# A change to a kernel

A Trainium2 kernel in raw Bass. Each change is traced through the code before it is run; then its result is given, and at the end why.

## The inputs

From the reference program:

~~~python
kernel_name = 'mk_conv_preact_d1_conv_nchw256_r2_aa4662'
_drawn_inputs = setup_inputs
def setup_inputs(seed: int=0):
    np.random.seed(seed)
    _w = jnp.asarray
    def _rec_inputs():
        import jax
        import jax.numpy as jnp
        _gk = jax.random.key(seed)
        x = -8.268e-05 + 0.9999 * jax.random.normal(jax.random.fold_in(_gk, 1), (32, 128, 56, 56), jnp.float32)
        return x
    x = _rec_inputs()
    def _L0_conv_setup():
        import jax, jax.numpy as jnp
        import numpy as np
        EPS = 0.0001
        def _zca_forward(x, weight, bias, groups=16):
            N, C, H, W = x.shape
            G = groups
            c = C // G
            M = N * H * W
            xf = jnp.transpose(x, (1, 0, 2, 3)).reshape(C, M)
            mu = jnp.mean(xf, axis=1, keepdims=True)
            xc = xf - mu
            xg = xc.reshape(G, c, M)
            cov = jnp.einsum('gim,gjm->gij', xg, xg) / M
            cov = cov + EPS * jnp.eye(c, dtype=x.dtype)
            e, v = jnp.linalg.eigh(cov)
            inv_sqrt = jax.lax.rsqrt(e)
            proj = jnp.einsum('gik,gk,gjk->gij', v, inv_sqrt, v)
            xw = jnp.einsum('gij,gjm->gim', proj, xg).reshape(C, M)
            out = xw * weight + bias
            return jnp.transpose(out.reshape(C, N, H, W), (1, 0, 2, 3))
        key = jax.random.key(seed)
        k1, k2 = jax.random.split(key)
        N, C, H, W = (32, 128, 56, 56)
        x = jax.random.normal(k1, (N, C, H, W), dtype=jnp.float32)
        weight = jax.random.uniform(k2, (C, 1), dtype=jnp.float32)
        bias = jnp.zeros((C, 1), dtype=jnp.float32)
        return {'x': x, 'weight': weight, 'bias': bias}
    _L0_conv_all = _L0_conv_setup()
    _L0_conv_in = {k: v for k, v in _L0_conv_all.items() if k in ('weight', 'bias')}
    del _L0_conv_all
    return {'x': x, 'L0_conv_weight': _L0_conv_in['weight'], 'L0_conv_bias': _L0_conv_in['bias']}
def setup_inputs(seed=0):
    import zlib
    import numpy as np
    out = dict(_drawn_inputs(seed))
    spreads = {'L0_conv_bias': (0.0, 0.1)}
    factors = {}
    for name, (base, spread) in spreads.items():
        noise = np.random.default_rng([zlib.crc32(name.encode()), seed]).standard_normal(out[name].shape)
        drawn = base * np.exp(spread * noise) if base else spread * noise
        out[name] = jnp.asarray(drawn.astype(out[name].dtype))
    for name, factor in factors.items():
        out[name] = (out[name] * factor).astype(out[name].dtype)
    return out
~~~

## The kernel

This version passes the check below.

~~~python
from contextlib import ExitStack
import numpy as np
import concourse.bass as bass
from concourse import mybir
ALU = mybir.AluOpType
ACT = mybir.ActivationFunctionType
AX = mybir.AxisListType
F32 = mybir.dt.float32
F16 = mybir.dt.float16
P = 128
N, C, HW = 32, 128, 56 * 56
CG = 8
GROUPS = C // CG
GN = 4
TILES = N * CG // P
SAMPLES = N // TILES
RING = 3
GN_EPS, ZCA_EPS = 1e-5, 1e-4
Y_SCALE = 256.0
TRACE = 8.002
BN = 448
BN_CHUNKS = HW // BN
SPLIT = 784
SPLITS = TILES * HW // SPLIT
LOW = 392
LOWS = TILES * HW // LOW
APPLY = 448
APPLY_CHUNKS = TILES * HW // APPLY
REST = HW % P
QUADS = TILES * (HW // (4 * P)) + 1
QT = HW // (4 * P)
HALF_SLOTS = 28
POLY = [(5.140391, -5.1224), (2.54983, -0.6431659), (2.47836, -0.6337678), (2.319821, -0.6127667),
        (2.036406, -0.5746435), (1.707804, -0.5293551), (1.528766, -0.5040983), (1.500535, -0.5000757)]
ITERS = len(POLY)
HOP_MU, HOP_COV = 0, 1
HOP_M = [None] + [2 * k + 1 for k in range(1, ITERS)]
HOP_YUZ = [2 * k + 2 for k in range(ITERS)]
HOP_T = 2 * ITERS + 1
HOP_V, HOP_ROOT, HOP_TURN = HOP_T + 1, HOP_T + 2, HOP_T + 3
HOPS = HOP_T + 4
READS = HOPS - 1
STAT_OPS = 12
MEAN_OPS = 3
POOL_OPS = 5
TAIL_OPS = 5
HOP_AT = [2] + [3 + k for k in range(1, HOP_TURN)] + [25]
GRAM_READ_AT = 5
STAT_MEAN_AT, STAT_VAR_AT = 13, 15
DVE_LAG = 4
BN_AT = [0, 1, 2, 3, 5, 6, 7, 8, 9, 10, 12, 13, 14, 15]
LOW_AT = [3 + (3 * p) // 2 for p in range(LOWS)]
QUAD_AT = [3 + 2 * q for q in range(QUADS)]
COLS = {}
_at = 0
for _name, _w in (("ident", P), ("avg", P), ("bmask", P), ("ones", P), ("gmask", 64), ("sel", CG),
                  ("e16", 2 * CG), ("expand", P), ("eps", CG), ("eye2", 2 * CG), ("eye15", CG),
                  ("ai", 2 * CG * ITERS)):
    COLS[_name] = (_at, _at + _w)
    _at += _w
CONST_COLS = _at
def constants():
    k = np.zeros((P, CONST_COLS), np.float32)
    p = np.arange(P)
    def put(name, a):
        lo, hi = COLS[name]
        k[:a.shape[0], lo:hi] = a
    put("ident", np.eye(P))
    put("avg", (p[:, None] // GN == p[None] // GN) / GN)
    put("bmask", p[:, None] // CG == p[None] // CG)
    put("ones", np.ones((P, P)))
    ch, part = p // 2, p % 2
    put("gmask", (ch[:, None] // CG == np.arange(64)[None] // CG) * np.where(part == 1, 1.0, 2.0)[:, None]
        / (N * HW * Y_SCALE ** 2))
    put("sel", ch[:, None] % CG == np.arange(CG)[None])
    e = (p[:, None] % CG == np.arange(CG)[None]) / (N * Y_SCALE)
    put("e16", np.concatenate([e, -2.0 * e], 1))
    put("expand", p[None] % CG == np.arange(CG)[:, None])
    eye = np.eye(CG)
    put("eps", eye * (ZCA_EPS / TRACE))
    put("eye2", np.concatenate([eye, eye], 1))
    put("eye15", 1.5 * eye)
    put("ai", np.concatenate([eye * a for a, b in POLY for _ in range(2)], 1))
    return k
def zca_residual(nc: bass.Bass, x: bass.AP, weight: bass.AP, bias: bass.AP, const: bass.AP, out: bass.AP):
    with ExitStack() as ctx:
        def sb(name, shape, dt=F32):
            return ctx.enter_context(nc.sbuf_tensor(name, shape, dt))
        def ps(name, shape, dt=F32):
            return ctx.enter_context(nc.psum_tensor(name, shape, dt))
        def sem(name):
            return ctx.enter_context(nc.semaphore(name))
        x_ring = sb("x_ring", [P, RING, TILES, HW])
        hl_ring = sb("hl_ring", [P, RING, TILES, HW, 2], F16)
        out_buf = sb("out_buf", [P, TILES, HW])
        hl_t = sb("hl_t", [P, 3, 4 * P, 2], F16)
        cst = sb("cst", [P, CONST_COLS])
        wb8 = sb("wb8", [CG, 2, GROUPS])
        wb = sb("wb", [P, GROUPS, 3])
        wb_g = sb("wb_g", [P, 3])
        bn = sb("bn", [P, TILES, BN_CHUNKS, 6])
        mv = sb("mv", [P, RING, TILES, 2])
        dev = sb("dev", [P, RING, TILES])
        var = sb("var", [P, TILES])
        vareps = sb("vareps", [P, TILES])
        root = sb("root", [P, TILES])
        rec = sb("rec", [P, TILES])
        scale = sb("scale", [P, RING, TILES])
        y_mul = sb("y_mul", [P, RING, TILES])
        neg_mean = sb("neg_mean", [P, RING, TILES])
        y_add = sb("y_add", [P, RING, TILES])
        dr = sb("dr", [P, TILES])
        drs = sb("drs", [P, 1])
        e_dr = sb("e_dr", [P, RING, 2 * CG])
        mu = sb("mu", [P, 2 * CG])
        g_masked = sb("g_masked", [P, 64])
        g_red = sb("g_red", [P, CG])
        cov = sb("cov", [CG, CG])
        pp = sb("pp", [CG, 2 * CG])
        yuz = sb("yuz", [CG, 3 * CG])
        tz = sb("tz", [CG, CG])
        res = sb("res", [CG, CG])
        zx = sb("zx", [CG, P])
        rmu = sb("rmu", [P, CG])
        pmu = sb("pmu", [P, 1])
        shift = sb("shift", [P, 1])
        pb = sb("pb", [P, P])
        rw = sb("rw", [P, TILES])
        a_mat = sb("a_mat", [P, TILES, P])
        a_hi = sb("a_hi", [P, RING, TILES, P], F16)
        a_lo = sb("a_lo", [P, RING, TILES, P], F16)
        fin_mul = sb("fin_mul", [P, RING, TILES])
        fin_add = sb("fin_add", [P, RING, TILES])
        ps_apply = ps("ps_apply", [P, 3, 512])
        ps_turn = ps("ps_turn", [P, 2, 512])
        ps_gram = ps("ps_gram", [P, 512])
        ps_small = ps("ps_small", [P, 512])
        ps_stat = ps("ps_stat", [P, 512])
        x_landed = [[sem(f"x_landed_{r}_{s}") for s in range(TILES)] for r in range(RING)]
        out_stored = [sem(f"out_stored_{s}") for s in range(TILES)]
        const_landed = sem("const_landed")
        wb_product = sem("wb_product")
        wb_ready = sem("wb_ready")
        bn_done = sem("bn_done")
        stat_step = sem("stat_step")
        stat_mm = sem("stat_mm")
        root_done = sem("root_done")
        y_ready = sem("y_ready")
        h_ready = sem("h_ready")
        l_ready = sem("l_ready")
        turned = sem("turned")
        turn_copied = sem("turn_copied")
        gram_done = sem("gram_done")
        gram_masked = sem("gram_masked")
        gram_reduced = sem("gram_reduced")
        solve_mm = sem("solve_mm")
        solve_read = sem("solve_read")
        cov_copied = sem("cov_copied")
        res_copied = sem("res_copied")
        tail_step = sem("tail_step")
        a_hi_ready = sem("a_hi_ready")
        a_lo_ready = sem("a_lo_ready")
        applied = sem("applied")
        out_ready = sem("out_ready")
        mean_step = sem("mean_step")
        pool_tail = sem("pool_tail")
        passed = sem("passed")
        x_dram = x.rearrange("(s n) (g c) h w -> g s n c (h w)", s=TILES, c=CG)
        out_dram = out.rearrange("(s n) (g c) h w -> g s n c (h w)", s=TILES, c=CG)
        def k_(name, rows=P):
            lo, hi = COLS[name]
            return cst[0:rows, lo:hi]
        ai = k_("ai", CG)
        s_mu = ps_small[:, 0:16]
        s_cov = ps_small[0:CG, 16:24]
        s_mm = ps_small[0:CG, 24:40]
        s_yuz = ps_small[0:CG, 56:80]
        s_t = ps_small[0:CG, 80:88]
        s_v = ps_small[0:CG, 88:96]
        s_zx = ps_small[0:CG, 96:224]
        s_root = ps_small[:, 224:232]
        s_mean = ps_stat[:, 0:2]
        s_var = ps_stat[:, 2:4]
        s_turn = ps_small[:, 256:512]
        s_wb = ps_small[:, 128:160]
        def wait_apart(eng, semaphore, value):
            eng.wait_ge(semaphore, value)
            eng.sem_inc(passed, 1)
        def ring_of(g, slot, c):
            return (APPLY_CHUNKS * slot + c) % 3
        def in_step(lo, i, hi=GROUPS):
            return not isinstance(i, int) or lo <= i < hi
        def pipeline(eng, step, first, loop_lo, loop_hi, last):
            for i in range(first, loop_lo):
                step(i, i % RING, (i + 1) // RING)
            with eng.Fori(0, (loop_hi - loop_lo) // RING) as trip:
                for u in range(RING):
                    step(trip * RING + (loop_lo + u), (loop_lo + u) % RING, trip + (loop_lo + u + 1) // RING)
            for i in range(loop_hi, last + 1):
                step(i, i % RING, (i + 1) // RING)
        FULL_LO, FULL_HI = 3, 3 + RING * 4
        LAST = GROUPS + 1
        assert FULL_HI + 1 <= GROUPS
        block = ctx.enter_context(nc.Block())
        @block.sync
        def _(sp):
            def load(g, slot, s):
                sp.dma_start(x_ring[:, slot, s, :], x_dram[g, s]).then_inc(x_landed[slot][s], 16)
            for s in range(TILES):
                load(0, 0, s)
            sp.dma_start(cst[:], const).then_inc(const_landed, 16)
            with nc.allow_non_contiguous_dma(reason="256 channel scalars, once"):
                sp.dma_start(wb8[:, 0, :], weight.rearrange("(g j) o -> j (g o)", j=CG)).then_inc(const_landed, 16)
                sp.dma_start(wb8[:, 1, :], bias.rearrange("(g j) o -> j (g o)", j=CG)).then_inc(const_landed, 16)
            for g in range(1, RING):
                for s in range(TILES):
                    load(g, g, s)
            def step(i, slot, visit):
                for s in range(TILES):
                    if in_step(0, i, GROUPS - RING):
                        sp.wait_ge(l_ready, LOWS * i + LOWS // TILES * (s + 1))
                        load(i + RING, slot, s)
                    if in_step(2, i, GROUPS + 2):
                        sp.wait_ge(out_ready, APPLY_CHUNKS * (i - 2) + APPLY_CHUNKS // TILES * (s + 1))
                        sp.dma_start(out_dram[i - 2, s], out_buf[:, s, :]).then_inc(out_stored[s], 16)
            pipeline(sp, step, 0, FULL_LO, FULL_LO + RING * 3, LAST)
            for s in range(TILES):
                sp.wait_ge(out_stored[s], 16 * GROUPS)
        @block.gpsimd
        def _(pool):
            def split(g, slot):
                wait_apart(pool, stat_step, STAT_OPS * (g + 1))
                for a in range(SPLITS + 1):
                    if a < SPLITS:
                        if a % (SPLITS // TILES) == 0 and (not isinstance(g, int) or g >= RING):
                            tiles = a // (SPLITS // TILES) + 1
                            wait_apart(pool, applied, APPLY_CHUNKS * (g - RING) + APPLY_CHUNKS // TILES * tiles)
                        y, h, by, plus = piece(slot, a)
                        nc.gpsimd.tensor_scalar(h, y, by, plus, ALU.mult, ALU.add).then_inc(h_ready, 1)
                    if a > 0:
                        y, h, by, plus = piece(slot, a - 1)
                        wait_apart(pool, h_ready, SPLITS * g + a)
                        nc.gpsimd.tensor_scalar(y, y, by, plus, ALU.mult, ALU.add).then_inc(y_ready, 1)
                    if a < MEAN_OPS:
                        mean_of_channels(g, slot, a)
                    if a == MEAN_OPS and in_step(0, g - 1):
                        tail_begin(g - 1, (slot - 1) % RING)
            def piece(slot, a):
                s, b = divmod(a, SPLITS // TILES)
                px = slice(b * SPLIT, (b + 1) * SPLIT)
                return (x_ring[:, slot, s, px], hl_ring[:, slot, s, px, 1],
                        y_mul[:, slot, s:s + 1], y_add[:, slot, s:s + 1])
            def mean_of_channels(g, slot, a):
                if a > 0:
                    wait_apart(pool, mean_step, MEAN_OPS * g + a)
                if a == 0:
                    ins = nc.gpsimd.tensor_tensor(dr[:], dev[:, slot], y_mul[:, slot], ALU.mult)
                if a == 1:
                    ins = nc.gpsimd.tensor_tensor(drs[:], dr[:, 0:1], dr[:, 1:2], ALU.add)
                if a == 2:
                    ins = nc.gpsimd.tensor_scalar(e_dr[:, slot], k_("e16"), drs[:, 0:1], None, ALU.mult)
                ins.then_inc(mean_step, 1)
            def tail_begin(g, slot):
                nc.gpsimd.tensor_copy(wb_g[:], wb[:, bass.ds(g, 1), :].rearrange("p a b -> p (a b)")).then_inc(pool_tail, 1)
                wait_apart(pool, pool_tail, POOL_OPS * g + 1)
                nc.gpsimd.tensor_scalar(rw[:], y_mul[:, slot], wb_g[:, 1:2], None, ALU.mult).then_inc(pool_tail, 1)
                nc.gpsimd.tensor_scalar(fin_mul[:, slot], scale[:, slot], 1.0, None, ALU.mult).then_inc(pool_tail, 1)
            def tail_end(g, slot):
                wait_apart(pool, tail_step, TAIL_OPS * (g + 1))
                nc.gpsimd.tensor_scalar(shift[:], pmu[:], wb_g[:, 0:1], wb_g[:, 2:3],
                                        ALU.mult, ALU.add).then_inc(pool_tail, 1)
                wait_apart(pool, pool_tail, POOL_OPS * g + 4)
                nc.gpsimd.tensor_scalar(fin_add[:, slot], neg_mean[:, slot], -1.0, shift[:, 0:1],
                                        ALU.mult, ALU.add).then_inc(pool_tail, 1)
            pool.wait_ge(wb_ready, 1)
            pool.wait_ge(const_landed, 48)
            def step(i, slot, visit):
                if in_step(0, i):
                    split(i, slot)
                elif in_step(0, i - 1):
                    tail_begin(i - 1, (slot - 1) % RING)
                if in_step(0, i - 1):
                    tail_end(i - 1, (slot - 1) % RING)
            pipeline(pool, step, -1, FULL_LO, FULL_HI, LAST)
        @block.vector
        def _(dve):
            def stats_rows(g, slot):
                wait_apart(dve, bn_done, TILES * BN_CHUNKS * (g + 1))
                for s in range(TILES):
                    nc.vector.bn_aggr(mv[:, slot, s, :], bn[:, s].rearrange("p b k -> p (b k)")).then_inc(stat_step, 1)
            def stats_mean(g, slot):
                dve.wait_ge(stat_mm, 2 * g + 1)
                nc.vector.tensor_tensor(dev[:, slot], mv[:, slot, :, 0], s_mean, ALU.subtract).then_inc(stat_step, 1)
                dve.wait_ge(stat_step, STAT_OPS * g + 3)
                for s in range(TILES):
                    d = dev[:, slot, s:s + 1]
                    nc.vector.scalar_tensor_tensor(out=var[:, s:s + 1], in0=d, scalar=d, in1=mv[:, slot, s, 1:2],
                                                   op0=ALU.mult, op1=ALU.add).then_inc(stat_step, 1)
                nc.vector.tensor_tensor(neg_mean[:, slot], dev[:, slot], mv[:, slot, :, 0],
                                        ALU.subtract).then_inc(stat_step, 1)
            def stats_var(g, slot):
                dve.wait_ge(stat_mm, 2 * g + 2)
                nc.vector.tensor_scalar(vareps[:], s_var, GN_EPS, 0.25 / Y_SCALE ** 2,
                                        ALU.add, ALU.mult).then_inc(stat_step, 1)
            def stats_end(g, slot, part):
                if part == 0:
                    dve.wait_ge(root_done, g + 1)
                    nc.vector.reciprocal(rec[:], root[:]).then_inc(stat_step, 1)
                if part == 1:
                    dve.wait_ge(stat_step, STAT_OPS * g + 8)
                    for s in range(TILES):
                        nc.vector.scalar_tensor_tensor(out=scale[:, slot, s:s + 1], in0=vareps[:, s:s + 1],
                                                       scalar=rec[:, s:s + 1], in1=root[:, s:s + 1],
                                                       op0=ALU.mult, op1=ALU.add).then_inc(stat_step, 1)
                if part == 2:
                    dve.wait_ge(stat_step, STAT_OPS * g + 10)
                    nc.vector.reciprocal(y_mul[:, slot], scale[:, slot]).then_inc(stat_step, 1)
                    dve.wait_ge(stat_step, STAT_OPS * g + 11)
                    nc.vector.tensor_tensor(y_add[:, slot], neg_mean[:, slot], y_mul[:, slot],
                                            ALU.mult).then_inc(stat_step, 1)
            def low_part(g, slot, p):
                if p % (LOWS // SPLITS) == 0:
                    dve.wait_ge(y_ready, SPLITS * g + p // (LOWS // SPLITS) + 1)
                s, b = divmod(p, LOWS // TILES)
                px = slice(b * LOW, (b + 1) * LOW)
                hl = hl_ring[:, slot, s, px]
                nc.vector.tensor_tensor(hl[:, :, 0], x_ring[:, slot, s, px], hl[:, :, 1],
                                        ALU.subtract).then_inc(l_ready, 1)
            def gram_masked_blocks(g):
                dve.wait_ge(gram_done, QUADS * (g + 1))
                nc.vector.tensor_tensor(g_masked[:], ps_gram[:, 0:64], k_("gmask"),
                                        ALU.mult).then_inc(gram_masked, 1)
            def gram_sum(g):
                dve.wait_ge(gram_masked, g + 1)
                nc.vector.tensor_reduce(g_red[:], g_masked[:].rearrange("p (n i) -> p i n", i=CG),
                                        AX.X, ALU.add).then_inc(gram_reduced, 1)
            def read_hop(g, slot, k):
                if k == HOP_COV:
                    dve.wait_ge(solve_mm, HOPS * g + k + 1)
                    nc.vector.scalar_tensor_tensor(out=cov[:], in0=s_cov, scalar=0.5 / TRACE, in1=k_("eps", CG),
                                                   op0=ALU.mult, op1=ALU.add).then_inc(cov_copied, 1)
                    dve.wait_ge(cov_copied, g + 1)
                    twice = cov[:].unsqueeze(1).broadcast_to([CG, 2, CG])
                    nc.vector.tensor_copy(yuz[:, 0:2 * CG].rearrange("p (a b) -> p a b", a=2), twice)
                    nc.vector.tensor_copy(yuz[:, 2 * CG:], k_("eye2", CG)[:, 0:CG])
                    nc.vector.scalar_tensor_tensor(out=pp[:].rearrange("p (a b) -> p a b", a=2), in0=twice,
                                                   scalar=POLY[0][1],
                                                   in1=ai[:, 0:2 * CG].rearrange("p (a b) -> p a b", a=2),
                                                   op0=ALU.mult, op1=ALU.add).then_inc(solve_read, 1)
                if k in HOP_M[1:]:
                    it = HOP_M.index(k)
                    dve.wait_ge(solve_mm, HOPS * g + k + 1)
                    nc.vector.scalar_tensor_tensor(out=pp[:], in0=s_mm, scalar=POLY[it][1],
                                                   in1=ai[:, 2 * CG * it:2 * CG * (it + 1)],
                                                   op0=ALU.mult, op1=ALU.add).then_inc(solve_read, 1)
                if k == HOP_V:
                    dve.wait_ge(solve_mm, HOPS * g + k + 1)
                    nc.vector.scalar_tensor_tensor(out=res[:], in0=s_v, scalar=-0.5, in1=k_("eye15", CG),
                                                   op0=ALU.mult, op1=ALU.add).then_inc(res_copied, 1)
                if k == HOP_ROOT:
                    dve.wait_ge(solve_mm, HOPS * g + k + 1)
                    nc.vector.tensor_tensor(pb[:].rearrange("p (n c) -> p n c", c=CG),
                                            s_root.unsqueeze(1).broadcast_to([P, SAMPLES, CG]),
                                            k_("bmask").rearrange("p (n c) -> p n c", c=CG),
                                            ALU.mult).then_inc(tail_step, 1)
                    nc.vector.tensor_tensor(rmu[:], s_root, mu[:, 0:CG], ALU.mult).then_inc(tail_step, 1)
                    dve.wait_ge(pool_tail, POOL_OPS * g + 2)
                    dve.wait_ge(tail_step, TAIL_OPS * g + 2)
                    for s in range(TILES):
                        nc.vector.scalar_tensor_tensor(out=a_mat[:, s], in0=pb[:], scalar=rw[:, s:s + 1],
                                                       in1=k_("ident"), op0=ALU.mult,
                                                       op1=ALU.add).then_inc(tail_step, 1)
                    nc.vector.tensor_reduce(pmu[:], rmu[:], AX.X, ALU.add).then_inc(tail_step, 1)
                if k == HOP_TURN:
                    dve.wait_ge(a_hi_ready, g + 1)
                    nc.vector.tensor_tensor(a_lo[:, slot].rearrange("p s c -> p (s c)"), s_turn,
                                            a_hi[:, slot].rearrange("p s c -> p (s c)"),
                                            ALU.subtract).then_inc(solve_read, 1)
            dve.wait_ge(wb_product, 1)
            nc.vector.tensor_scalar(wb[:, :, 0], s_wb[:, 0:GROUPS], -1.0 / TRACE ** 0.5, None, ALU.mult)
            nc.vector.tensor_scalar(wb[:, :, 1], s_wb[:, 0:GROUPS], 1.0 / (Y_SCALE * TRACE ** 0.5), None, ALU.mult)
            nc.vector.tensor_copy(wb[:, :, 2], s_wb[:, GROUPS:2 * GROUPS]).then_inc(wb_ready, 1)
            dve.wait_ge(wb_ready, 1)
            def step(i, slot, visit):
                nslot = (slot + 1) % RING
                for j in range(HALF_SLOTS):
                    if j - DVE_LAG in HOP_AT and in_step(0, i - 1):
                        read_hop(i - 1, (slot - 1) % RING, HOP_AT.index(j - DVE_LAG))
                    elif j - DVE_LAG + HALF_SLOTS in HOP_AT and in_step(0, i - 2):
                        read_hop(i - 2, (slot - 2) % RING, HOP_AT.index(j - DVE_LAG + HALF_SLOTS))
                    if in_step(0, i - 1):
                        if j == GRAM_READ_AT:
                            gram_masked_blocks(i - 1)
                        if j == GRAM_READ_AT + 1:
                            gram_sum(i - 1)
                    if j in LOW_AT and in_step(0, i):
                        low_part(i, slot, LOW_AT.index(j))
                    if j in BN_AT and in_step(0, i + 1):
                        s, b = divmod(BN_AT.index(j), BN_CHUNKS)
                        if b == 0:
                            dve.wait_ge(x_landed[nslot][s], 16 * (visit + 1))
                        nc.vector.bn_stats(bn[:, s, b, :],
                                           x_ring[:, nslot, s, b * BN:(b + 1) * BN]).then_inc(bn_done, 1)
                    if in_step(0, i + 1):
                        if j == STAT_MEAN_AT + DVE_LAG - 1:
                            stats_rows(i + 1, nslot)
                        if j == STAT_MEAN_AT + DVE_LAG + 1:
                            stats_mean(i + 1, nslot)
                        if j == STAT_VAR_AT + DVE_LAG + 1:
                            stats_var(i + 1, nslot)
                        if 0 <= j - (STAT_VAR_AT + DVE_LAG + 3) < 3:
                            stats_end(i + 1, nslot, j - (STAT_VAR_AT + DVE_LAG + 3))
            pipeline(dve, step, -1, FULL_LO, FULL_HI, LAST)
        @block.scalar
        def _(act):
            def stats_root(g, slot):
                act.wait_ge(stat_step, STAT_OPS * g + 7)
                nc.scalar.activation(root[:], vareps[:], ACT.Sqrt).then_inc(root_done, 1)
            def copy_turned(g, slot, q):
                act.wait_ge(turned, QUADS * g + q + 1)
                before = q - 3 if q >= 3 else max(b for b in range(QUADS) if b % 3 == q % 3) - QUADS
                if before >= 0 or not isinstance(g, int) or g > 0:
                    act.wait_ge(gram_done, QUADS * g + before + 1)
                rows, cols = (P, 4 * P) if q < QUADS - 1 else (REST, TILES * P)
                dst = hl_t[0:rows, q % 3, 0:cols].rearrange("p c k -> p (c k)").bitcast(F32)
                nc.scalar.copy(dst, ps_turn[0:rows, q % 2, 0:cols]).then_inc(turn_copied, 1)
            def finish(g, slot, c):
                s, b = divmod(c, APPLY_CHUNKS // TILES)
                if b == 0:
                    act.wait_ge(pool_tail, POOL_OPS * (g + 1))
                    if not isinstance(g, int) or g > 0:
                        act.wait_ge(out_stored[s], 16 * g)
                act.wait_ge(applied, APPLY_CHUNKS * g + c + 1)
                bank = ring_of(g, slot, c)
                nc.scalar.activation(out_buf[:, s, b * APPLY:(b + 1) * APPLY], ps_apply[:, bank, 0:APPLY],
                                     ACT.Identity, bias=fin_add[:, slot, s:s + 1],
                                     scale=fin_mul[:, slot, s:s + 1]).then_inc(out_ready, 1)
            def read_hop(g, slot, k):
                def copy(dst, src):
                    act.wait_ge(solve_mm, HOPS * g + k + 1)
                    nc.scalar.copy(dst, src).then_inc(solve_read, 1)
                if k == HOP_MU:
                    copy(mu[:], s_mu)
                if k in HOP_YUZ[:-1]:
                    copy(yuz[:], s_yuz)
                if k == HOP_YUZ[-1]:
                    copy(yuz[:, 2 * CG:], s_yuz[:, 2 * CG:])
                if k == HOP_T:
                    copy(tz[:], s_t)
                if k == HOP_V:
                    act.wait_ge(res_copied, g + 1)
                    copy(zx[:], s_zx)
                if k == HOP_TURN:
                    act.wait_ge(solve_mm, HOPS * g + k + 1)
                    nc.scalar.copy(a_hi[:, slot].rearrange("p s c -> p (s c)"), s_turn).then_inc(a_hi_ready, 1)
            def step(i, slot, visit):
                for j in range(HALF_SLOTS):
                    if j in HOP_AT and in_step(0, i - 1):
                        read_hop(i - 1, (slot - 1) % RING, HOP_AT.index(j))
                    if j == STAT_VAR_AT + 2 and in_step(0, i + 1):
                        stats_root(i + 1, (slot + 1) % RING)
                    if j % 2 == 1 and in_step(0, i - 2):
                        finish(i - 2, (slot - 2) % RING, j // 2)
                    if j - 1 in QUAD_AT and in_step(0, i):
                        copy_turned(i, slot, QUAD_AT.index(j - 1))
                    if j == 0 and in_step(0, i - 1):
                        copy_turned(i - 1, (slot - 1) % RING, QUADS - 1)
            pipeline(act, step, -1, FULL_LO, FULL_HI, LAST)
        @block.tensor
        def _(pe):
            def product(out_, lhsT, rhs, start=True, stop=True):
                return nc.tensor.matmul(out_, lhsT, rhs, start=start, stop=stop, skip_group_check=True)
            def turn(g, slot, q):
                s = min(q // QT, TILES - 1)
                end = min((q - s * QT + 1) * 4 * P, HW) if q < QUADS - 1 else HW
                low = LOWS * g + LOWS // TILES * s + (end - 1) // LOW + 1
                if q < QUADS - 1:
                    pe.wait_ge(l_ready, low)
                else:
                    wait_apart(pe, l_ready, low)
                for b in range(4 if q < QUADS - 1 else TILES):
                    if q < QUADS - 1:
                        s, px, n = q // QT, (q % QT * 4 + b) * P, P
                    else:
                        s, px, n = b, HW - REST, REST
                    words = hl_ring[:, slot, s, px:px + n].rearrange("p c k -> p (c k)").bitcast(F32)
                    ins = nc.tensor.transpose(ps_turn[0:n, q % 2, b * P:(b + 1) * P], words, k_("ident"))
                ins.then_inc(turned, 1)
            def gram(g, q):
                pe.wait_ge(turn_copied, QUADS * g + q + 1)
                if q == 0 and (not isinstance(g, int) or g > 0):
                    pe.wait_ge(gram_masked, g)
                full = q < QUADS - 1
                rows, blocks = (P, 4) if full else (REST, TILES)
                for b in range(blocks):
                    for half in range(2):
                        pair = hl_t[0:rows, q % 3, b * P + half * 64:b * P + half * 64 + 64]
                        first = q == 0 and b == 0 and half == 0
                        last = not full and b == blocks - 1 and half == 1
                        ins = product(ps_gram[:, 0:64], pair.rearrange("p c k -> p (c k)"), pair[:, :, 1],
                                      start=first, stop=last)
                ins.then_inc(gram_done, 1)
            def apply(g, slot, c):
                s, b = divmod(c, APPLY_CHUNKS // TILES)
                if c == 0:
                    pe.wait_ge(solve_read, READS * (g + 1))
                if not isinstance(g, int) or APPLY_CHUNKS * g + c >= 3:
                    pe.wait_ge(out_ready, APPLY_CHUNKS * g + c - 2)
                hl = hl_ring[:, slot, s, b * APPLY:(b + 1) * APPLY]
                dst = ps_apply[:, ring_of(g, slot, c), 0:APPLY]
                product(dst, a_hi[:, slot, s], hl[:, :, 1], True, False)
                product(dst, a_hi[:, slot, s], hl[:, :, 0], False, False)
                product(dst, a_lo[:, slot, s], hl[:, :, 1], False, True).then_inc(applied, 1)
            def hop(g, slot, k):
                y, u, z = yuz[:, 0:CG], yuz[:, CG:2 * CG], yuz[:, 2 * CG:]
                p_, pt = pp[:, 0:CG], pp[:, CG:]
                ins = None
                if k != HOP_TURN and (not isinstance(g, int) or READS * g + k > 0):
                    wait_apart(pe, solve_read, READS * g + k)
                if k == HOP_MU:
                    wait_apart(pe, mean_step, MEAN_OPS * (g + 1))
                    ins = product(s_mu, k_("ones"), e_dr[:, slot])
                if k == HOP_COV:
                    wait_apart(pe, gram_reduced, g + 1)
                    product(s_cov, k_("sel"), g_red[:], True, False)
                    product(s_cov, g_red[:], k_("sel"), False, False)
                    ins = product(s_cov, mu[0:1, 0:CG], mu[0:1, CG:], False, True)
                if k in HOP_M[1:]:
                    product(s_mm[:, 0:CG], z, y)
                    ins = product(s_mm[:, CG:], y, z)
                if k in HOP_YUZ:
                    if k != HOP_YUZ[-1]:
                        product(s_yuz[:, 0:CG], u, p_)
                        product(s_yuz[:, CG:2 * CG], p_, u)
                    ins = product(s_yuz[:, 2 * CG:], pt, z)
                if k == HOP_T:
                    ins = product(s_t, cov[:], z)
                if k == HOP_V:
                    product(s_v, z, tz[:])
                    ins = product(s_zx, z, k_("expand", CG))
                if k == HOP_ROOT:
                    ins = product(s_root, zx[:], res[:])
                if k == HOP_TURN:
                    wait_apart(pe, tail_step, TAIL_OPS * g + 4)
                    for s in range(TILES):
                        ins = nc.tensor.transpose(s_turn[:, s * P:(s + 1) * P], a_mat[:, s], k_("ident"))
                ins.then_inc(solve_mm, 1)
            pe.wait_ge(const_landed, 48)
            product(s_wb, k_("expand", CG), wb8[:].rearrange("p a g -> p (a g)")).then_inc(wb_product, 1)
            pe.wait_ge(wb_ready, 1)
            def step(i, slot, visit):
                for j in range(HALF_SLOTS):
                    if j in HOP_AT and in_step(0, i - 1):
                        hop(i - 1, (slot - 1) % RING, HOP_AT.index(j))
                    if j in (STAT_MEAN_AT, STAT_VAR_AT) and in_step(0, i + 1):
                        g, nslot = i + 1, (slot + 1) % RING
                        if j == STAT_MEAN_AT:
                            wait_apart(pe, stat_step, STAT_OPS * g + 2)
                            product(s_mean, k_("avg"), mv[:, nslot, :, 0]).then_inc(stat_mm, 1)
                        else:
                            wait_apart(pe, stat_step, STAT_OPS * g + 5)
                            product(s_var, k_("avg"), var[:]).then_inc(stat_mm, 1)
                    if j % 2 == 0 and in_step(0, i - 2):
                        apply(i - 2, (slot - 2) % RING, j // 2)
                    if j in QUAD_AT and in_step(0, i):
                        q = QUAD_AT.index(j)
                        turn(i, slot, q)
                        if q > 0:
                            gram(i, q - 1)
                    if j == 1 and in_step(0, i - 1):
                        gram(i - 1, QUADS - 1)
            pipeline(pe, step, -1, FULL_LO, FULL_HI, LAST)
_INS = ["x", "L0_conv_weight", "L0_conv_bias"]
_OUTS = [((N, C, 56, 56), "float32")]
def kernel(**inputs):
    import numpy as _np
    import concourse.bacc as _bacc
    from concourse import mybir as _mybir
    from concourse.bass_utils import run_bass_kernel_spmd as _run
    nc = _bacc.Bacc("TRN2", target_bir_lowering=False, num_devices=1)
    arrays, args = {}, []
    for name in _INS:
        a = _np.ascontiguousarray(inputs[name])
        arrays[f"in_{name}_dram"] = a
        args.append(nc.dram_tensor(f"in_{name}_dram", a.shape, _mybir.dt.from_np(a.dtype), kind="ExternalInput").ap())
    a = constants()
    arrays["const_dram"] = a
    args.append(nc.dram_tensor("const_dram", a.shape, _mybir.dt.from_np(a.dtype), kind="ExternalInput").ap())
    for i, (shape, dtype) in enumerate(_OUTS):
        dt = _mybir.dt.from_np(_np.dtype(dtype))
        args.append(nc.dram_tensor(f"out_{i}_dram", shape, dt, kind="ExternalOutput").ap())
    zca_residual(nc, *args)
    r = _run(nc, [arrays], core_ids=[0])
    return r.results[0]["out_0_dram"]
~~~

## The check

Each version is built for the chip and then run in the instruction-level simulator with its race detector on. The run must end, and the outputs must be finite and agree with the reference within bounds. A version can fail by a data race, a semaphore race, a deadlock, NaN or inf, wrong values, a read of memory that it has not written, or a refusal by the build. The simulator fills memory that was never written with NaN and refuses most reads of bytes that still belong to an earlier tile. The race detector takes semaphore waits and drains, with what follows from them, as order. Queue order serves between TensorE's matmuls and transposes, except in the row-tile case below; on another engine it does not order a compute instruction's write after an earlier compute instruction's read, whatever the distance. It also counts as data races, when nothing orders them, two engines on one PSUM bank and 32-partition quadrant, reads included; two matmuls from different row tiles of one tiling mode into one bank and quadrant; and two Pool instructions in which different Q7 cores both read or both write the same 16 partitions, the cores being counted from each operand's start partition. A wait on an engine's compute instruction covers its earlier compute instructions. Most reads of SBUF or PSUM bytes last written under another tensor's name are refused, padding included.

## Change 1, to the kernel above

~~~diff
--- before.py
+++ after.py
@@ -42,7 +42,7 @@
 READS = HOPS - 1
 STAT_OPS = 12
 MEAN_OPS = 3
-POOL_OPS = 5
+POOL_OPS = 3
 TAIL_OPS = 5
 HOP_AT = [2] + [3 + k for k in range(1, HOP_TURN)] + [25]
 GRAM_READ_AT = 5
@@ -163,6 +163,7 @@
         applied = sem("applied")
         out_ready = sem("out_ready")
         mean_step = sem("mean_step")
+        shift_step = sem("shift_step")
         pool_tail = sem("pool_tail")
         passed = sem("passed")
         x_dram = x.rearrange("(s n) (g c) h w -> g s n c (h w)", s=TILES, c=CG)
@@ -265,13 +266,6 @@
                 wait_apart(pool, pool_tail, POOL_OPS * g + 1)
                 nc.gpsimd.tensor_scalar(rw[:], y_mul[:, slot], wb_g[:, 1:2], None, ALU.mult).then_inc(pool_tail, 1)
                 nc.gpsimd.tensor_scalar(fin_mul[:, slot], scale[:, slot], 1.0, None, ALU.mult).then_inc(pool_tail, 1)
-            def tail_end(g, slot):
-                wait_apart(pool, tail_step, TAIL_OPS * (g + 1))
-                nc.gpsimd.tensor_scalar(shift[:], pmu[:], wb_g[:, 0:1], wb_g[:, 2:3],
-                                        ALU.mult, ALU.add).then_inc(pool_tail, 1)
-                wait_apart(pool, pool_tail, POOL_OPS * g + 4)
-                nc.gpsimd.tensor_scalar(fin_add[:, slot], neg_mean[:, slot], -1.0, shift[:, 0:1],
-                                        ALU.mult, ALU.add).then_inc(pool_tail, 1)
             pool.wait_ge(wb_ready, 1)
             pool.wait_ge(const_landed, 48)
             def step(i, slot, visit):
@@ -279,8 +273,6 @@
                     split(i, slot)
                 elif in_step(0, i - 1):
                     tail_begin(i - 1, (slot - 1) % RING)
-                if in_step(0, i - 1):
-                    tail_end(i - 1, (slot - 1) % RING)
             pipeline(pool, step, -1, FULL_LO, FULL_HI, LAST)
         @block.vector
         def _(dve):
@@ -427,7 +419,9 @@
             def finish(g, slot, c):
                 s, b = divmod(c, APPLY_CHUNKS // TILES)
                 if b == 0:
-                    act.wait_ge(pool_tail, POOL_OPS * (g + 1))
+                    if s == 0:
+                        act.wait_ge(pool_tail, POOL_OPS * (g + 1))
+                        act.wait_ge(shift_step, 2 * (g + 1))
                     if not isinstance(g, int) or g > 0:
                         act.wait_ge(out_stored[s], 16 * g)
                 act.wait_ge(applied, APPLY_CHUNKS * g + c + 1)
@@ -453,6 +447,12 @@
                 if k == HOP_TURN:
                     act.wait_ge(solve_mm, HOPS * g + k + 1)
                     nc.scalar.copy(a_hi[:, slot].rearrange("p s c -> p (s c)"), s_turn).then_inc(a_hi_ready, 1)
+                    act.wait_ge(tail_step, TAIL_OPS * (g + 1))
+                    nc.scalar.activation(shift[:], pmu[:], ACT.Identity, bias=wb_g[:, 2:3],
+                                         scale=wb_g[:, 0:1]).then_inc(shift_step, 1)
+                    act.wait_ge(shift_step, 2 * g + 1)
+                    nc.scalar.activation(fin_add[:, slot], neg_mean[:, slot], ACT.Identity, bias=shift[:],
+                                         scale=-1.0).then_inc(shift_step, 1)
             def step(i, slot, visit):
                 for j in range(HALF_SLOTS):
                     if j in HOP_AT and in_step(0, i - 1):
~~~

### Trace

1. The diff, hunk by hunk:
   - `POOL_OPS` goes 5 to 3, changing every `pool_tail` target.
   - A semaphore `shift_step` is added.
   - Pool's `tail_end` is deleted: its two tensor_scalar writes (`shift`, `fin_add`) and its waits on `tail_step` and `pool_tail`.
   - Pool's `step` loses the call.
   - `finish` waits on `pool_tail` and `shift_step`, only for s == 0.
   - ACT's HOP_TURN gains a `tail_step` wait and two activations. They read `pmu`, `wb_g`, `neg_mean`, `shift` and write `shift`, `fin_add`.

2. Count of `pool_tail`. `tail_begin` increments three times: copy, rw, fin_mul. Group 0 ends at 3, group 15 at 48. Pool waits for 3g+1 after the copy; DVE waits for 3g+2 before using rw; ACT waits for 3(g+1). For g=0: 1, 2, 3. For g=15: 46, 47, 48. The counts match.

3. Count of `shift_step`. Two ACT increments per group and two waits, 2g+1 and 2(g+1), both on ACT. For g=0 they are 1 and 2; for g=15, 31 and 32. The sole incrementing engine is ACT and `shift` is waited for before it is used as bias, so this semaphore is sound.

4. Operand legality. `pmu`, `shift` are [128,1] F32 in SBUF; `neg_mean[:, slot]` and `fin_add[:, slot]` are [128,2]. ACTIVATE computes func(scale*in+bias) and accepts [128,1] pointers for scale and bias, as the Trainium skill's ScalarE page states. shift = wb_g[0]*pmu + wb_g[2] and fin_add = -neg_mean + shift match the deleted arithmetic. Values and placement are legal.

5. Does ACT see `pmu` and `wb_g` of its own group? The wait `tail_step, TAIL_OPS * (g + 1)` covers 1+1+2+1 = 5 DVE increments, the last being the `pmu` reduce. DVE had waited for `pool_tail` at 3g+2, after the `wb_g` copy. Thus both inputs are written and ordered before the read. `neg_mean` is a DVE write earlier than the same wait. Reads after writes close.

6. Can the new `tail_step` wait deadlock? ACT is at step g+1, j=25. DVE issues HOP_ROOT at j = 22+4 = 26 (HOP_AT[19] = 3+19 = 22). It needs `solve_mm` of ROOT (PE j=22), `pool_tail` 3g+2 and prior low parts, the last at j = 3+22 = 25, which need Pool's split(g+1). Pool there waits for `applied` up to 14(g-2)+14, a group applied one step earlier. PE at j=25 waits for `tail_step` 5g+4, from the same DVE block. None of these needs an ACT instruction issued after the new wait, so no cycle arises.

7. The deleted block also took a wait off Pool: `wait_apart(pool, tail_step, TAIL_OPS * (g + 1))`. It ran in Pool's step g+1, before step g+2 where `tail_begin(g + 1)` overwrites `wb_g` and `rw`. Both are single buffers without a slot axis. The question is whether another wait still orders those overwrites after the readers of group g.

8. Waits on Pool before `tail_begin(g+1)`, called inside split(g+2) at a == 3:
   - `stat_step` at 12(g+3).
   - `applied` at 14(g-1)+7, at a=0 only; the next is at a=4, later than a=3.
   - `h_ready`, `mean_step`, `pool_tail`: Pool's own.
   With g=4: stat_step 84, applied 49, and then `wb_g` and `rw` of group 5 are written.

9. How far does stat_step 84 reach on DVE? Its last increment for group 6 is in `stats_end` part 2, in DVE step i=5 at j = 15+4+3+2 = 24. DVE reads `rw` of group 4 (`scalar=rw[:, s:s + 1]`) in HOP_ROOT of the same step at j=26. That is after the increment in program order, so the wait does not cover it.

10. How far does it reach on ACT? The stats chain includes `root_done` at 7, incremented by ACT in step 5 at j=17. ACT reads `wb_g` of group 4 at j=25 of that step, later again. ACT itself must wait for tail_step 25, met only after DVE's j=26. So stat_step does not order this reader either.

11. How far does applied 49 reach? It is apply(3, c=6), in PE step 5 at j=12. PE's prior waits there include hop(4) only up to about k=9; HOP_ROOT comes at j=22. Hence it implies neither tail_step 25 nor the ACT activation.

12. Same test on the first groups, g=0. `tail_begin(1)` runs in split(2). Its waits are stat_step 36 and own semaphores, since g=2 < RING drops the `applied` wait. stat_step 36 is given by DVE in step 1 at j=24; `rw` of group 0 is read at j=26 and `wb_g` by ACT at j=25. Unordered from the first overwrite. For the last, g=14: `tail_begin(15)` runs in Pool step 16 through the `elif`, with no split(16) and so without even a `stat_step` wait. After split(15), Pool has stat_step 192, from DVE step 14, and applied 14*12+14 = 182. The readers of group 14 are in step 15. The end is unordered as well.

13. Does Pool's work between a=0 and a=3 order anything? Four h pieces and three y pieces of 784 elements delay the write but wait on no DVE or ACT reader. Delay is not an order for the detector.

14. Remaining overwrites. `pmu` of g+1 by DVE follows solve_mm hops of g+1, which need ACT copies issued after the `pmu` read. `shift` is reused after tail_step of g+1, and a slot of `fin_add` after tail_step of g+3, each of which carries the same chain. `neg_mean` has three slots and its rewrite follows later hops. Those close.

15. Forecast. Certain by lack of ordering: Pool's write of `rw` against DVE's read, and Pool's write of `wb_g` against ACT's new read. Both first arise between group 0's readers and group 1's `tail_begin`. Wrong values would be a consequence only on an unlucky schedule; no semaphore fault or deadlock precedes them. A data race is expected.

Verdict before the run: it fails with a data race (chance of passing: 4 in 100).

### Result

The version failed with a data race.

~~~text
RaceCondition: Single-core race (core 0)
WRITE(wb_g) without proper synchronization with prior op READ(wb_g) which is Activation instruction #40, but this WRITE is only synchronized with Activation instructions through #31.
Prior Instruction I-1737 : ACT Activation wait:S[tail_step]>=5 out=[dt.float32@shift_set:[[1, 128], [1, 1]]] in=[dt.float32@pmu_set:[[1, 128], [1, 1]], dt.float32@wb_g_set+2:[[3, 128], [1, 1]], dt.float32@wb_g_set:[[3, 128], [1, 1]], 0] func=ActivationFunctionType.Identity  update:S[shift_step]++1
Current Instruction I-353 :  PL TensorCopy out=[dt.float32@wb_g_set:[[3, 128], [1, 3]]] in=[dt.float32@wb_set+3:[[48, 128], [1, 3]]]  update:S[pool_tail]++1
~~~

## Trying a fix

Step 12 holds: I-1737, waiting for `tail_step` 5, is group 0's `wb_g` read; I-353 is group 1's copy, ordered only through Activation #31, not #40. One `shift_step` wait before the copy also reaches `rw`'s DVE readers through ACT's `tail_step` wait.

~~~diff
--- before.py
+++ after.py
@@ -263,4 +263,6 @@
                 ins.then_inc(mean_step, 1)
             def tail_begin(g, slot):
+                if not isinstance(g, int) or g > 0:
+                    wait_apart(pool, shift_step, 2 * g)
                 nc.gpsimd.tensor_copy(wb_g[:], wb[:, bass.ds(g, 1), :].rearrange("p a b -> p (a b)")).then_inc(pool_tail, 1)
                 wait_apart(pool, pool_tail, POOL_OPS * g + 1)
~~~

For group 1 the target is 2, given by ACT's `fin_add` write after `tail_step` 5; the last target is 30. That orders the overwrites of `wb_g` and `rw`, and also covers Pool's own earlier `wb_g` read through DVE's `pool_tail` wait. Those increments need only group g-1 tails and group g pieces, both issued before this wait, so a deadlock is unlikely. A hidden race around the moved `shift` or `fin_add` is the remaining risk. Chance of passing: 89 in 100.

The patched version passed the check.

The run confirms that one `shift_step` wait before `tail_begin`'s writes closes the reported race, and the check finds no other fault; it was not run on a chip. It cures the fault. Against change 1, Pool's later pieces in that `split` now wait for the previous group's tail; in the original kernel all of that `split` came after this tail, through the wait in `tail_end`. "need only group g-1 tails and group g pieces" is false: ACT also passes `stats_root(g+1)`, whose statistics `split(g+1)` has already awaited.

## Why change 1 failed

The deciding rule is the message's: a write must be ordered after an earlier read by another engine. The Trainium skill's architecture page says the engines run independently and that unsynchronised access to the same memory is a real hazard.

Before the change, the `tail_step` wait in `tail_end` protected DVE's read of `rw`, while `wb_g` had only Pool readers. The change made ACT a reader of `wb_g` and left Pool no wait that covers that read, so a chip could give ACT group 1's weight and bias (not run).

The trace in hindsight. The forecast was right, and step 12 decided it: the waits before `tail_begin(1)` cover neither reader of group 0. Steps 8 and 9 hold on a recount too.

The second race that the trace named, Pool's write of `rw` against DVE's read, follows from the code, but the message does not report it. The patched version orders that write as well, since ACT's increment comes after its wait for DVE's `tail_step`.

To carry over. When a block is moved off an engine, list the later overwrites on that engine that its waits protected. List also the buffers that the moved block now reads from its new engine. For each buffer or slot that is overwritten, check that a remaining wait covers the earlier reads, or add a wait on a count that is given by the last reader or ordered after it.
